# Interleaving the layer-output transposes with the three-product matmul steps on the tensor engine

A Trainium2 kernel in raw Bass, reviewed for correctness before it was run.

## The reference

~~~python
import numpy as np
import jax
import jax.numpy as jnp
def _softmax(x, axis=-1):
    return jax.nn.softmax(x, axis=axis)
def _gelu(x):
    return jax.nn.gelu(x, approximate=True)
def _silu(x):
    return jax.nn.silu(x)
def _sigmoid(x):
    return jax.nn.sigmoid(x)
def _layernorm(x, axis=-1, eps=1e-05):
    m = jnp.mean(x, axis=axis, keepdims=True)
    v = jnp.var(x, axis=axis, keepdims=True)
    return (x - m) / jnp.sqrt(v + eps)
def _scatter_add(tgt, idx, src, axis=0):
    return tgt.at[idx].add(src)
def _segment_sum(src, seg, n):
    return jax.ops.segment_sum(src, seg, n)
kernel_name = 'mk_rec_standalone_d1_rec_r8_7edb0b'
def setup_inputs(seed: int=0):
    np.random.seed(seed)
    _w = jnp.asarray
    def _rec_inputs():
        import jax
        import jax.numpy as jnp
        _rk = jax.random.key(seed)
        r_x = -0.000520686 + 1.00062 * jax.random.normal(jax.random.fold_in(_rk, 1), (512, 2, 1024), jnp.float32)
        return r_x
    r_x = _rec_inputs()
    def _L0_rec_setup():
        import jax, jax.numpy as jnp
        import numpy as np
        B, L, D, F = (1024, 2, 1024, 4096)
        key = jax.random.key(seed)
        k1, k2, k3 = jax.random.split(key, 3)
        scale = 1.0 / np.sqrt(D)
        x = jax.random.normal(k1, (B, L, D), dtype=jnp.float32)
        W_enc = jax.random.normal(k2, (L, D, F), dtype=jnp.float32) * scale
        b_enc = jnp.zeros((F,), dtype=jnp.float32)
        W_dec = jax.random.normal(k3, (L, F, D), dtype=jnp.float32) * scale
        b_dec = jnp.zeros((L, D), dtype=jnp.float32)
        return {'x': x, 'W_enc': W_enc, 'b_enc': b_enc, 'W_dec': W_dec, 'b_dec': b_dec}
    _L0_rec_all = _L0_rec_setup()
    _L0_rec_in = {k: v for k, v in _L0_rec_all.items() if k in ('W_enc', 'b_enc', 'W_dec', 'b_dec')}
    del _L0_rec_all
    return {'r_x': r_x, 'L0_rec_W_enc': _L0_rec_in['W_enc'], 'L0_rec_b_enc': _L0_rec_in['b_enc'], 'L0_rec_W_dec': _L0_rec_in['W_dec'], 'L0_rec_b_dec': _L0_rec_in['b_dec']}
def reference(r_x, L0_rec_W_enc, L0_rec_b_enc, L0_rec_W_dec, L0_rec_b_dec):
    import jax
    import jax.numpy as jnp
    def _L0_rec_ref(x, W_enc, b_enc, W_dec, b_dec):
        import jax, jax.numpy as jnp
        import numpy as np
        B, L, D, F = (1024, 2, 1024, 4096)
        f = jax.nn.relu(jnp.einsum('bld,ldf->bf', x, W_enc) + b_enc)
        x_hat = jnp.einsum('bf,lfd->bld', f, W_dec) + b_dec
        return x_hat
    y = _L0_rec_ref(r_x, L0_rec_W_enc, L0_rec_b_enc, L0_rec_W_dec, L0_rec_b_dec)
    return y
_drawn_inputs = setup_inputs
def setup_inputs(seed=0):
    import zlib
    import numpy as np
    out = dict(_drawn_inputs(seed))
    spreads = {'L0_rec_b_enc': (0.0, 0.1), 'L0_rec_b_dec': (0.0, 0.1)}
    factors = {}
    for name, (base, spread) in spreads.items():
        noise = np.random.default_rng([zlib.crc32(name.encode()), seed]).standard_normal(out[name].shape)
        drawn = base * np.exp(spread * noise) if base else spread * noise
        out[name] = jnp.asarray(drawn.astype(out[name].dtype))
    for name, factor in factors.items():
        out[name] = (out[name] * factor).astype(out[name].dtype)
    return out
~~~

## The kernel before

This version passed the check below.

~~~python
from contextlib import ExitStack
import concourse.bass as bass
from concourse import mybir
def autoencoder_kernel(nc, xT, w_enc, b_enc, w_dec, b_dec, outT):
    F32 = mybir.dt.float32
    F32R = mybir.dt.float32r
    ACT = mybir.ActivationFunctionType
    ALU = mybir.AluOpType
    P = 128
    K, B = xT.shape
    LAYERS, F, D = w_dec.shape
    HB = B // 2
    C = 512
    PAIRS = 8
    RAW = 4
    WARM = 12
    assert LAYERS == 2 and K == 2 * PAIRS * P and B == 512 and D == 2 * C and F == 8 * C
    RUNS = [("enc1", True, [0, 1, 2, 3], 0), ("enc2", False, [0, 1, 2, 3], 0), ("dec1", False, [0, 1], 0),
            ("dec2", True, [0, 1], 0), ("dec3", True, [1, 0], PAIRS), ("dec4", False, [1, 0], PAIRS)]
    CHUNKS = [(r, kind, four, c, base) for r, (kind, four, cs, base) in enumerate(RUNS) for c in cs]
    UNBROKEN = 11
    EMPTIED = [0 if n == UNBROKEN else 1 for n in range(len(CHUNKS))]
    STEPS = len(CHUNKS) * PAIRS
    RUN_FIRST = [PAIRS * next(n for n, ch in enumerate(CHUNKS) if ch[0] == r) for r in range(len(RUNS))]
    RUN_LAST = [PAIRS * max(n for n, ch in enumerate(CHUNKS) if ch[0] == r) for r in range(len(RUNS))]
    FOUR = [CHUNKS[s // PAIRS][2] for s in range(STEPS)]
    BLOCKS = []
    for s in range(STEPS):
        before = BLOCKS[-1][1] if s else 0
        BLOCKS.append((before + 2, before + (4 if FOUR[s] else 3)))
    COPIES = {"enc1": 3, "enc2": 0, "dec1": 3, "dec2": 2, "dec3": 2, "dec4": 0}
    SUMS = {"enc1": 3, "enc2": 4, "dec1": 0, "dec2": 2, "dec3": 2, "dec4": 4}
    FOLDS = {"enc1": 0, "enc2": 0, "dec1": 0, "dec2": 5, "dec3": 5, "dec4": 0}
    FOLDED = [16 * sum(FOLDS[ch[1]] * e for ch, e in zip(CHUNKS[:n], EMPTIED))
              for n in range(len(CHUNKS) + 1)]
    COPIED = [sum(COPIES[ch[1]] * e for ch, e in zip(CHUNKS[:n], EMPTIED)) for n in range(len(CHUNKS) + 1)]
    SUMMED = [sum(SUMS[ch[1]] * e for ch, e in zip(CHUNKS[:n], EMPTIED)) for n in range(len(CHUNKS) + 1)]
    FREES = {"enc1": [(True, 1), (True, 2), (True, 3), (False, 1)],
             "enc2": [(False, 2), (False, 3), (False, 4)],
             "dec4": [(False, 2), (False, 3), (False, 4)],
             "dec1": [(True, 1), (True, 2), (True, 3)],
             "dec2": [(True, 1), (True, 2), (False, 1), (False, 2)],
             "dec3": [(True, 1), (True, 2), (False, 1), (False, 2)]}
    def by_dma(s):
        return 4 <= s < PAIRS
    def dve_sums_of(s):
        if by_dma(s):
            return 2
        return 3 if FOUR[s] else 1
    W_SUMS = [0]
    for s in range(STEPS):
        W_SUMS.append(W_SUMS[-1] + dve_sums_of(s))
    TILE_STEP = [1, 2, 3, 4, 5, 5, 6, 6]
    TILED = [n for n, ch in enumerate(CHUNKS)
             if n and (CHUNKS[n - 1][1] == "enc2" or CHUNKS[n - 1][1] == "dec4")]
    def form_step(r, i):
        return i - 1 if r == 0 else RUN_LAST[r - 1] + 2 + (11 * i + 3) // 7
    FORMS_AT = {}
    for r in range(len(RUNS)):
        for i in range(PAIRS):
            FORMS_AT.setdefault(form_step(r, i), []).append((r, i))
    w_enc = w_enc.rearrange("l d f -> (l d) f").rearrange("(i p h) f -> i h p f", h=2, p=P)
    x_pairs = xT.rearrange("(i p h) b -> p i h b", h=2, p=P)
    with ExitStack() as ctx:
        def sbuf(name, shape, dt=F32):
            return ctx.enter_context(nc.sbuf_tensor(name, shape, dt))
        def sem(name):
            return ctx.enter_context(nc.semaphore(name))
        place = sbuf("place", [P, 76, HB])
        forms = sbuf("forms", [P, PAIRS, 2, 4, HB], F32R)
        w_raw = sbuf("w_raw", [P, RAW, 4 * C])
        w_split = sbuf("w_split", [P, 2, 2, 2, 2 * C], F32R)
        s_sum = sbuf("s_sum", [P, 2, HB])
        ident = sbuf("ident", [P, P])
        zeros = sbuf("zeros", [P, C], mybir.dt.bfloat16)
        b_enc_sb = sbuf("b_enc_sb", [P, F // P])
        b_dec_sb = sbuf("b_dec_sb", [P, LAYERS * D // P])
        sums = ctx.enter_context(nc.psum_tensor("sums", [P, 8, C], F32))
        w_loaded = [sem(f"w_loaded{s}") for s in range(RAW)]
        w_summed = [sem(f"w_summed{s}") for s in range(RAW)]
        x_loaded = [sem(f"x_loaded{i}") for i in range(PAIRS + 1)]
        piece_loaded = [sem(f"piece_loaded{i}") for i in range(3)]
        begun_hi = sem("begun_hi")
        begun_lo = sem("begun_lo")
        bias_loaded = sem("bias_loaded")
        zeros_set = sem("zeros_set")
        ident_set = sem("ident_set")
        w_sums_done = sem("w_sums_done")
        hi_done = sem("hi_done")
        lo_done = sem("lo_done")
        form_begun = sem("form_begun")
        form_summed = sem("form_summed")
        form_hi = sem("form_hi")
        form_lo = sem("form_lo")
        multiplied = sem("multiplied")
        copied = sem("copied")
        summed = sem("summed")
        folded = sem("folded")
        transposed = sem("transposed")
        tile_out = sem("tile_out")
        tail_out = [sem("tail_out_act"), sem("tail_out_dve")]
        stored = sem("stored")
        T_PLACE = 72
        X_PLACE = [56, 60, 64, 68, 0, 4, T_PLACE, 48]
        X_AGAIN = 0
        def pair_place(r, i):
            if r < 2:
                return (X_AGAIN if r == 1 and i == PAIRS - 1 else X_PLACE[i]), 2
            q = i + RUNS[r][3]
            return (q // 4) * 16 + (q % 4) * 2, 8
        def whole(block):
            return place[:, block:block + 4, :].rearrange("p (m h) b -> p m (h b)", m=2)
        def out_place(n):
            _, kind, _, c, _ = CHUNKS[n]
            if kind in ("enc1", "enc2"):
                a, b = 8 * (1 + 2 * c), 8 * (2 + 2 * c)
                return a, b, a + 4, b + 4
            if c == 0:
                return 64, T_PLACE, 20, 68
            return 0, 8, 12, 4
        V_PLACE, U2, U3 = 16, 24, 28
        OUT_PLACE = 32
        TAIL_BANK = [6, 7, 0, 1, 2, 3, 6, 7]
        def w_pos(s, p, n=1):
            return w_raw[:, s % RAW, p * C:(p + n) * C]
        def split(s, q, part):
            n = 2 if q == 0 or FOUR[s] else 1
            return w_split[:, s % 2, q, part, 0:n * C]
        def banks(p):
            return sums[:, 2 * p:2 * p + 2, :]
        def form_counts(r, i):
            return r * PAIRS + i + 1
        block = ctx.enter_context(nc.Block())
        def store_tile(queue, e, t):
            row = e * D + t * P
            src = OUT_PLACE + e * 16 + 2 * t
            queue.dma_start(outT[row:row + P, :], place[:, src:src + 2, :]).then_inc(stored, 16)
        @block.sync
        def _(sp):
            def load_w(s):
                _, kind, four, c, base = CHUNKS[s // PAIRS]
                i = s % PAIRS + base
                if kind in ("enc1", "enc2"):
                    cols = slice(c * 2 * C, (c + 1) * 2 * C)
                    top, low = w_enc[i, 0, :, cols], w_enc[i, 1, :, cols]
                else:
                    row = (i // 4) * 8 * P + (i % 4) * P
                    top, low = w_dec[c, row:row + P, :], w_dec[c, row + 4 * P:row + 5 * P, :]
                if s >= RAW:
                    sp.wait_ge(lo_done, 2 * (s - RAW + 1))
                if four:
                    sp.dma_start(w_pos(s, 0, 2), top).then_inc(w_loaded[s % RAW], 16)
                    sp.dma_start(w_pos(s, 2, 2), low).then_inc(w_loaded[s % RAW], 16)
                else:
                    sp.dma_start(w_pos(s, 0), top[:, C:2 * C]).then_inc(w_loaded[s % RAW], 16)
                    sp.dma_start(w_pos(s, 1, 2), low).then_inc(w_loaded[s % RAW], 16)
            def load_x(i, block, loaded):
                sp.dma_start(whole(block), x_pairs[:, i, :, :]).then_inc(loaded, 16)
            def store(e):
                for t in range(8):
                    if e == 1:
                        sp.wait_ge(tile_out, 32 + t + 1)
                    else:
                        sp.wait_ge(tail_out[t % 2], t // 2 + (1 if t < 4 else 3))
                    if e == 1 or t not in (4, 6):
                        store_tile(sp, e, t)
            first_x = whole(X_PLACE[0])
            sp.dma_start(first_x[:, 0, :], x_pairs[:, 0, 0, :]).then_inc(piece_loaded[0], 16)
            sp.dma_start(w_pos(0, 0), w_enc[0, 0, :, 0:C]).then_inc(piece_loaded[1], 16)
            sp.dma_start(first_x[:, 1, :], x_pairs[:, 0, 1, :]).then_inc(x_loaded[0], 16)
            sp.dma_start(w_pos(0, 1), w_enc[0, 0, :, C:2 * C]).then_inc(piece_loaded[2], 16)
            sp.dma_start(w_pos(0, 3), w_enc[0, 1, :, C:2 * C]).then_inc(w_loaded[0], 16)
            sp.dma_start(w_pos(0, 2), w_enc[0, 1, :, 0:C]).then_inc(w_loaded[0], 16)
            for s in range(1, RAW):
                load_x(s, X_PLACE[s], x_loaded[s])
                load_w(s)
            sp.dma_start(b_enc_sb[:], b_enc).then_inc(bias_loaded, 16)
            sp.dma_start(b_dec_sb[:], b_dec).then_inc(bias_loaded, 16)
            for s in range(RAW, PAIRS):
                load_x(s, X_PLACE[s], x_loaded[s])
                load_w(s)
            again = form_step(1, 4) + RAW
            for s in range(PAIRS, STEPS):
                load_w(s)
                if s == again:
                    sp.wait_ge(form_lo, form_counts(1, 4))
                    load_x(PAIRS - 1, X_AGAIN, x_loaded[PAIRS])
            store(1)
            store(0)
            sp.wait_ge(stored, 16 * 16)
        @block.gpsimd
        def _(pool):
            nc.gpsimd.memset(ident[:], 0.0).then_inc(ident_set, 1)
            pool.wait_ge(ident_set, 1)
            nc.gpsimd.affine_select(out=ident[:], in_=ident[:], compare_op=ALU.not_equal, fill=1.0,
                                    base=0, pattern=[[-1, P]], channel_multiplier=1).then_inc(ident_set, 1)
            for s in range(PAIRS):
                if by_dma(s):
                    pool.wait_ge(w_loaded[s % RAW], 32 * (s // RAW + 1))
                    pool.dma_start(w_pos(s, 1), w_pos(s, 0),
                                   accum_op=ALU.add).then_inc(w_summed[s % RAW], 16)
            def fold(dst, src):
                pool.dma_start(whole(dst), whole(src), accum_op=ALU.add).then_inc(folded, 16)
            for n, (_, kind, _, _, _) in enumerate(CHUNKS):
                if not FOLDS[kind] or not EMPTIED[n]:
                    continue
                y11, y12, y21, y22 = out_place(n)
                pool.wait_ge(copied, COPIED[n + 1])
                fold(y11, U2)
                pool.wait_ge(summed, SUMMED[n + 1])
                fold(U3, V_PLACE)
                fold(y21, V_PLACE)
                pool.wait_ge(folded, FOLDED[n] + 48)
                fold(y12, U3)
                fold(y22, U3)
        @block.scalar
        def _(act):
            def hi(s, q):
                act.wait_ge(w_loaded[s % RAW], 32 * (s // RAW + 1))
                if by_dma(s):
                    act.wait_ge(w_summed[s % RAW], 16)
                if q or not by_dma(s):
                    act.wait_ge(w_sums_done, W_SUMS[s + 1])
                if s >= 2:
                    act.wait_ge(multiplied, BLOCKS[s - 2][q])
                n = 2 if q == 0 or FOUR[s] else 1
                nc.scalar.copy(split(s, q, 0), w_pos(s, 2 * q, n)).then_inc(hi_done, 1)
            def form_his(r, i):
                at, kh = pair_place(r, i)
                if r < 2:
                    act.wait_ge(x_loaded[PAIRS if r == 1 and i == PAIRS - 1 else i], 16)
                else:
                    act.wait_ge(tile_out, 16 if r < 4 else 32)
                if r > 0:
                    act.wait_ge(multiplied, BLOCKS[RUN_LAST[r - 1] + i][1])
                if RUNS[r][1]:
                    nc.scalar.copy(forms[:, i, 0, 0:3:2, :],
                                   place[:, at:at + kh + 2:kh + 1, :]).then_inc(form_hi, 1)
                    act.wait_ge(form_summed, form_counts(r, i))
                    nc.scalar.copy(forms[:, i, 0, 1:4:2, :], s_sum[:]).then_inc(form_hi, 1)
                else:
                    nc.scalar.copy(forms[:, i, 0, 1, :], place[:, at + kh, :]).then_inc(form_hi, 1)
                    act.wait_ge(form_summed, form_counts(r, i))
                    nc.scalar.copy(forms[:, i, 0, 0:3:2, :], s_sum[:]).then_inc(form_hi, 1)
            def copy_out(n, k):
                kind = CHUNKS[n][1]
                y11, y12, y21, y22 = out_place(n)
                if kind == "enc1":
                    dst, p = [(y11, 0), (y12, 1), (y21, 2)][k]
                    if n >= 2:
                        act.wait_ge(form_lo, form_counts(0, 7) if n == 2 else form_counts(1, 3))
                elif kind == "dec1":
                    dst, p = [(y22, 0), (y11, 1), (y12, 2)][k]
                    if n == 8:
                        act.wait_ge(transposed, 32)
                    else:
                        act.wait_ge(form_lo, form_counts(3, 3))
                else:
                    dst, p = [(U2, 0), (U3, 1)][k]
                    act.wait_ge(form_lo, form_counts(3, PAIRS - 1))
                    act.wait_ge(summed, SUMMED[n])
                    act.wait_ge(folded, FOLDED[n])
                act.wait_ge(multiplied, BLOCKS[n * PAIRS + PAIRS - 1][0] - 2 + p + 1)
                negative = kind != "enc1" and dst in (y22, U3)
                nc.scalar.activation(whole(dst), banks(p), ACT.Copy,
                                     scale=-1.0 if negative else 1.0).then_inc(copied, 1)
            def tile(t):
                c, j = t // 8, t % 8
                act.wait_ge(transposed, t + 1)
                src = sums[:, 6 + t % 2, :]
                if c < 4:
                    if t == 0:
                        act.wait_ge(bias_loaded, 32)
                        act.wait_ge(form_lo, form_counts(1, PAIRS - 1))
                    at = 16 * c + 2 * j
                    col = c * 8 + j
                    nc.scalar.activation(place[:, at:at + 2, :], src, ACT.Relu,
                                         bias=b_enc_sb[:, col:col + 1]).then_inc(tile_out, 1)
                else:
                    if t == 32:
                        act.wait_ge(form_lo, form_counts(5, PAIRS - 1))
                    at = OUT_PLACE + 16 + 2 * j
                    col = D // P + j
                    nc.scalar.activation(place[:, at:at + 2, :], src, ACT.Identity,
                                         bias=b_dec_sb[:, col:col + 1]).then_inc(tile_out, 1)
            at, kh = pair_place(0, 0)
            act.wait_ge(piece_loaded[0], 16)
            nc.scalar.copy(forms[:, 0, 0, 0, :], place[:, at, :]).then_inc(begun_hi, 1)
            act.wait_ge(piece_loaded[1], 16)
            nc.scalar.copy(split(0, 0, 0)[:, 0:C], w_pos(0, 0)).then_inc(begun_hi, 1)
            act.wait_ge(x_loaded[0], 16)
            nc.scalar.copy(forms[:, 0, 0, 2, :], place[:, at + kh + 1, :]).then_inc(form_hi, 1)
            act.wait_ge(form_summed, 1)
            nc.scalar.copy(forms[:, 0, 0, 1:4:2, :], s_sum[:]).then_inc(form_hi, 1)
            act.wait_ge(w_sums_done, 1)
            nc.scalar.copy(split(0, 0, 0)[:, C:2 * C], w_pos(0, 1)).then_inc(hi_done, 1)
            for s in range(STEPS):
                n, k = s // PAIRS, s % PAIRS
                if s:
                    hi(s, 0)
                emptied = n > 0 and EMPTIED[n - 1]
                if emptied and k == 1 and COPIES[CHUNKS[n - 1][1]] > 2:
                    copy_out(n - 1, 2)
                hi(s, 1)
                if emptied and k == 0 and COPIES[CHUNKS[n - 1][1]] > 1:
                    copy_out(n - 1, 0)
                    copy_out(n - 1, 1)
                for r, i in FORMS_AT.get(s, ()):
                    form_his(r, i)
                for m in TILED:
                    for j in range(8):
                        if s == m * PAIRS + TILE_STEP[j] + 2:
                            tile(TILED.index(m) * 8 + j)
            for j in range(8):
                if TILE_STEP[j] + 2 >= PAIRS:
                    tile(32 + j)
            def last_tile(j, half, ready):
                act.wait_ge(transposed, 40 + ready)
                b = slice(0, 2) if half is None else slice(half, half + 1)
                at = OUT_PLACE + 2 * j
                src = sums[:, TAIL_BANK[j], :].rearrange("p (h b) -> p h b", h=2)
                nc.scalar.activation(place[:, at + b.start:at + b.stop, :], src[:, b, :], ACT.Identity,
                                     bias=b_dec_sb[:, j:j + 1]).then_inc(tail_out[0], 1)
            last_tile(0, None, 1)
            last_tile(2, None, 3)
            last_tile(4, 1, 5)
            last_tile(6, 1, 7)
            last_tile(4, 0, 9)
            last_tile(6, 0, 11)
            act.wait_ge(tail_out[0], 5)
            store_tile(act, 0, 4)
            act.wait_ge(tail_out[0], 6)
            store_tile(act, 0, 6)
        @block.vector
        def _(dve):
            def add(out, a, b, op=ALU.add):
                return nc.vector.tensor_tensor(out, a, b, op)
            def w_sums(s):
                first = W_SUMS[s]
                dve.wait_ge(w_loaded[s % RAW], 32 * (s // RAW + 1))
                if by_dma(s):
                    dve.wait_ge(w_summed[s % RAW], 16)
                else:
                    dst, src = (1, 0) if FOUR[s] else (0, 2)
                    add(w_pos(s, dst), w_pos(s, dst), w_pos(s, src)).then_inc(w_sums_done, 1)
                    if not FOUR[s]:
                        return
                    first += 1
                    dve.wait_ge(w_sums_done, first)
                add(w_pos(s, 3), w_pos(s, 3), w_pos(s, 1)).then_inc(w_sums_done, 1)
                dve.wait_ge(w_sums_done, first + 1)
                add(w_pos(s, 2), w_pos(s, 2), w_pos(s, 3)).then_inc(w_sums_done, 1)
            def lo(s, q):
                dve.wait_ge(hi_done, 2 * s + q + 1)
                n = 2 if q == 0 or FOUR[s] else 1
                add(split(s, q, 1), w_pos(s, 2 * q, n), split(s, q, 0).bitcast(F32),
                    ALU.subtract).then_inc(lo_done, 1)
            def form_sums(r, i):
                at, kh = pair_place(r, i)
                if r < 2:
                    dve.wait_ge(x_loaded[PAIRS if r == 1 and i == PAIRS - 1 else i], 16)
                else:
                    dve.wait_ge(tile_out, 16 if r < 4 else 32)
                if r or i:
                    dve.wait_ge(form_lo, form_counts(r, i) - 1)
                if RUNS[r][1]:
                    add(s_sum[:, 0, :], place[:, at + kh + 1, :], place[:, at + 1, :],
                        ALU.subtract).then_inc(form_begun, 1)
                    dve.wait_ge(form_begun, form_counts(r, i))
                    add(s_sum[:, 1, :], s_sum[:, 0, :], place[:, at, :]).then_inc(form_summed, 1)
                else:
                    add(s_sum[:], place[:, at:at + kh + 1:kh, :], place[:, at + 1:at + kh + 2:kh, :],
                        ALU.subtract).then_inc(form_begun, 1)
                    dve.wait_ge(form_begun, form_counts(r, i))
                    add(s_sum[:, 1, :], s_sum[:, 1, :], s_sum[:, 0, :],
                        ALU.subtract).then_inc(form_summed, 1)
            def form_lo_direct(r, i):
                at, kh = pair_place(r, i)
                dve.wait_ge(form_hi, 2 * form_counts(r, i) - 1)
                if RUNS[r][1]:
                    add(forms[:, i, 1, 0:3:2, :], place[:, at:at + kh + 2:kh + 1, :],
                        forms[:, i, 0, 0:3:2, :].bitcast(F32), ALU.subtract)
                else:
                    add(forms[:, i, 1, 1, :], place[:, at + kh, :],
                        forms[:, i, 0, 1, :].bitcast(F32), ALU.subtract)
            def form_lo_sums(r, i):
                dve.wait_ge(form_hi, 2 * form_counts(r, i))
                which = slice(1, 4, 2) if RUNS[r][1] else slice(0, 3, 2)
                dve.wait_ge(form_summed, form_counts(r, i))
                add(forms[:, i, 1, which, :], s_sum[:], forms[:, i, 0, which, :].bitcast(F32),
                    ALU.subtract).then_inc(form_lo, 1)
            def take_out(n, k):
                kind = CHUNKS[n][1]
                y11, y12, y21, y22 = (whole(at) for at in out_place(n))
                u2, v = whole(U2), whole(V_PLACE)
                ready = BLOCKS[n * PAIRS + PAIRS - 1][0] - 2
                before = SUMMED[n]
                sub = ALU.subtract
                if k == 1 and before:
                    dve.wait_ge(summed, before)
                if kind == "enc1":
                    dve.wait_ge(copied, COPIED[n] + k)
                    if k == 1:
                        dve.wait_ge(multiplied, ready + 4)
                        op = add(y22, banks(3), y11, sub)
                    elif k == 2:
                        dve.wait_ge(summed, before + 1)
                        op = add(y12, y22, y12, sub)
                    else:
                        op = add(y21, y21, y22, sub)
                elif kind in ("enc2", "dec4"):
                    if n < len(CHUNKS) - 1:
                        dve.wait_ge(multiplied, ready + (1 if k <= 2 else k - 1))
                    else:
                        dve.wait_ge(multiplied, BLOCKS[STEPS - 3][1] + 2 * (1 if k <= 2 else k - 1))
                    if kind == "dec4":
                        dve.wait_ge(folded, FOLDED[n])
                    if k == 1:
                        op = add(y22, y12 if kind == "enc2" else y22, banks(0), sub)
                    elif k == 2 and kind == "enc2":
                        op = add(y21, y21, banks(0))
                    elif k == 2:
                        op = add(y21, banks(0), y21, sub)
                    elif k == 3:
                        op = add(y11, y11, banks(1))
                    else:
                        op = add(y12, y12, banks(2))
                else:
                    first = kind == "dec2" or n == UNBROKEN + 1
                    if k == 1:
                        dve.wait_ge(copied, COPIED[n])
                        dve.wait_ge(folded, FOLDED[n])
                        dve.wait_ge(multiplied, ready + 3)
                        op = add(y21, y22 if first else y21, banks(2), sub)
                    else:
                        dve.wait_ge(copied, COPIED[n + 1])
                        dve.wait_ge(multiplied, ready + 4)
                        op = add(v, banks(3), u2, sub)
                op.then_inc(summed, 1)
            nc.vector.memset(zeros[:], 0.0).then_inc(zeros_set, 1)
            at, kh = pair_place(0, 0)
            dve.wait_ge(begun_hi, 1)
            add(forms[:, 0, 1, 0, :], place[:, at, :], forms[:, 0, 0, 0, :].bitcast(F32),
                ALU.subtract).then_inc(begun_lo, 1)
            dve.wait_ge(begun_hi, 2)
            add(split(0, 0, 1)[:, 0:C], w_pos(0, 0), split(0, 0, 0)[:, 0:C].bitcast(F32),
                ALU.subtract).then_inc(begun_lo, 1)
            form_sums(0, 0)
            dve.wait_ge(piece_loaded[2], 16)
            add(w_pos(0, 1), w_pos(0, 1), w_pos(0, 0)).then_inc(w_sums_done, 1)
            dve.wait_ge(form_hi, 1)
            add(forms[:, 0, 1, 2, :], place[:, at + kh + 1, :], forms[:, 0, 0, 2, :].bitcast(F32),
                ALU.subtract)
            form_lo_sums(0, 0)
            dve.wait_ge(hi_done, 1)
            add(split(0, 0, 1)[:, C:2 * C], w_pos(0, 1), split(0, 0, 0)[:, C:2 * C].bitcast(F32),
                ALU.subtract).then_inc(lo_done, 1)
            dve.wait_ge(w_loaded[0], 32)
            dve.wait_ge(w_sums_done, 1)
            add(w_pos(0, 3), w_pos(0, 3), w_pos(0, 1)).then_inc(w_sums_done, 1)
            dve.wait_ge(w_sums_done, 2)
            add(w_pos(0, 2), w_pos(0, 2), w_pos(0, 3)).then_inc(w_sums_done, 1)
            for s in range(STEPS):
                n, k = s // PAIRS, s % PAIRS
                kind = CHUNKS[n - 1][1] if n and EMPTIED[n - 1] else None
                if k == 1 and kind in ("enc2", "dec4"):
                    for m in range(1, 5):
                        take_out(n - 1, m)
                if k == 1 and kind in ("dec2", "dec3"):
                    take_out(n - 1, 1)
                for r, i in FORMS_AT.get(s, ()):
                    form_sums(r, i)
                late = s < PAIRS or k == 1 and kind in ("dec2", "dec3")
                if s + 1 < STEPS and not late:
                    w_sums(s + 1)
                if s:
                    lo(s, 0)
                if k == 1 and kind in ("dec2", "dec3"):
                    take_out(n - 1, 2)
                if k == 1 and kind == "enc1":
                    take_out(n - 1, 1)
                lo(s, 1)
                if late:
                    w_sums(s + 1)
                for r, i in FORMS_AT.get(s, ()):
                    form_lo_direct(r, i)
                    form_lo_sums(r, i)
                if k == 1 and kind == "enc1":
                    take_out(n - 1, 2)
                    take_out(n - 1, 3)
            def last_tile(j, half, ready):
                dve.wait_ge(transposed, 40 + ready)
                b = slice(0, 2) if half is None else slice(half, half + 1)
                at = OUT_PLACE + 2 * j
                src = sums[:, TAIL_BANK[j], :].rearrange("p (h b) -> p h b", h=2)
                nc.vector.tensor_scalar(place[:, at + b.start:at + b.stop, :], src[:, b, :],
                                        b_dec_sb[:, j:j + 1], None, ALU.add).then_inc(tail_out[1], 1)
            def last_sum(m):
                dve.wait_ge(multiplied, BLOCKS[STEPS - 3][1] + 5 + m)
                y12 = whole(out_place(len(CHUNKS) - 1)[1])[:, m, :]
                add(y12, y12, sums[:, 4 + m, :]).then_inc(summed, 1)
            for m in range(1, 4):
                take_out(len(CHUNKS) - 1, m)
            last_sum(0)
            last_tile(1, None, 2)
            last_tile(3, None, 4)
            last_tile(5, 1, 6)
            last_tile(7, 1, 8)
            last_sum(1)
            last_tile(5, 0, 10)
            last_tile(7, 0, 12)
        @block.tensor
        def _(pe):
            def multiply(s, products, rows=(0, 1), signal=True):
                n, k = s // PAIRS, s % PAIRS
                r, kind, four, c, _ = CHUNKS[n]
                if n * PAIRS == RUN_FIRST[r] and s > 0:
                    pe.wait_ge(form_lo, form_counts(r, k))
                for p in products:
                    q = p // 2
                    if s == 0 and p == 0:
                        pe.wait_ge(begun_lo, 2)
                    elif s == 0 and p == 1:
                        pe.wait_ge(form_lo, 1)
                        pe.wait_ge(lo_done, 1)
                    elif p % 2 == 0:
                        pe.wait_ge(hi_done, 2 * s + q + 1)
                        pe.wait_ge(lo_done, 2 * s + q + 1)
                    begins = k == 0 and n != UNBROKEN + 1
                    if begins and n > 0:
                        old = FREES[CHUNKS[n - 1][1]]
                        if p < len(old):
                            copy, number = old[p]
                            if copy:
                                pe.wait_ge(copied, COPIED[n - 1] + number)
                            else:
                                pe.wait_ge(summed, SUMMED[n - 1] + number)
                        elif kind == "dec2":
                            pe.wait_ge(tile_out, 32)
                    cols = slice((p % 2) * C, (p % 2 + 1) * C)
                    w_hi, w_lo = split(s, q, 0)[:, cols], split(s, q, 1)[:, cols]
                    for m in rows:
                        out = sums[:, 2 * p + m, :]
                        v_hi = forms[:, k, 0, p, m * P:(m + 1) * P]
                        v_lo = forms[:, k, 1, p, m * P:(m + 1) * P]
                        nc.tensor.matmul(out, v_hi, w_hi, start=k == 0 and n != UNBROKEN + 1, stop=False)
                        nc.tensor.matmul(out, v_lo, w_hi, start=False, stop=False)
                        last = nc.tensor.matmul(out, v_hi, w_lo, start=False,
                                                stop=k == PAIRS - 1 and n != UNBROKEN)
                    if signal:
                        last.then_inc(multiplied, 1)
            def transpose(n, j, bank, blocks=(0, 1, 2, 3), signal=True):
                y11, y12, y21, y22 = out_place(n)
                top, low = (y11, y21) if j < 4 else (y12, y22)
                for b in blocks:
                    at = (top if b < 2 else low) + (b % 2) * 2 + (j % 4) // 2
                    src = place[:, at, (j % 2) * P:(j % 2 + 1) * P]
                    last = nc.tensor.transpose(sums[:, bank, b * P:(b + 1) * P], src, ident[:])
                if signal:
                    last.then_inc(transposed, 1)
            pe.wait_ge(zeros_set, 1)
            for _ in range(WARM):
                nc.tensor.matmul(sums[:, 7, :], zeros[:, 0:P], zeros[:], start=True, stop=True)
            for s in range(STEPS):
                n, k = s // PAIRS, s % PAIRS
                if s < STEPS - 2:
                    multiply(s, range(4 if FOUR[s] else 3))
                elif s == STEPS - 2:
                    multiply(s, [0])
                    multiply(s + 1, [0])
                if n in TILED:
                    for j in range(8):
                        if TILE_STEP[j] == k:
                            t = TILED.index(n) * 8 + j
                            if t == 0:
                                pe.wait_ge(ident_set, 2)
                            if j == 0:
                                pe.wait_ge(summed, SUMMED[n])
                            if t >= 2:
                                pe.wait_ge(tile_out, t - 1)
                            transpose(n - 1, j, 6 + t % 2)
            n = len(CHUNKS) - 1
            multiply(STEPS - 2, [1])
            multiply(STEPS - 1, [1])
            multiply(STEPS - 2, [2], rows=[0], signal=False)
            multiply(STEPS - 1, [2], rows=[0])
            multiply(STEPS - 2, [2], rows=[1], signal=False)
            pe.wait_ge(summed, SUMMED[n] + 3)
            for j in range(4):
                if j < 2:
                    pe.wait_ge(tile_out, 38 + j + 1)
                transpose(n, j, TAIL_BANK[j])
            for j in range(4, 8):
                if j >= 6:
                    pe.wait_ge(tail_out[j % 2], 1)
                transpose(n, j, TAIL_BANK[j], blocks=[2, 3])
            multiply(STEPS - 1, [2], rows=[1])
            pe.wait_ge(summed, SUMMED[n] + 4)
            for j in range(4, 8):
                pe.wait_ge(tail_out[j % 2], j // 2 + 1)
                transpose(n, j, TAIL_BANK[j], blocks=[0], signal=False)
            pe.wait_ge(summed, SUMMED[n] + 5)
            for j in range(4, 8):
                transpose(n, j, TAIL_BANK[j], blocks=[1])
def kernel(r_x, L0_rec_W_enc, L0_rec_b_enc, L0_rec_W_dec, L0_rec_b_dec):
    import numpy as np
    import concourse.bacc as bacc
    from concourse.bass_utils import run_bass_kernel_spmd
    x, w_enc, b_enc, w_dec, b_dec = (np.asarray(a) for a in (
        r_x, L0_rec_W_enc, L0_rec_b_enc, L0_rec_W_dec, L0_rec_b_dec))
    batch, layers, width = x.shape
    arrays = {
        "xT": np.ascontiguousarray(x.reshape(batch, layers * width).T),
        "w_enc": np.ascontiguousarray(w_enc),
        "b_enc": np.ascontiguousarray(b_enc.reshape(-1, 128).T),
        "w_dec": np.ascontiguousarray(w_dec),
        "b_dec": np.ascontiguousarray(b_dec.reshape(-1, 128).T),
    }
    nc = bacc.Bacc("TRN2", target_bir_lowering=False, num_devices=1)
    args = [nc.dram_tensor(name, a.shape, mybir.dt.from_np(a.dtype), kind="ExternalInput").ap()
            for name, a in arrays.items()]
    out = nc.dram_tensor("outT", (layers * width, batch), mybir.dt.float32, kind="ExternalOutput").ap()
    autoencoder_kernel(nc, *args, out)
    result = run_bass_kernel_spmd(nc, [arrays], core_ids=[0])
    outT = result.results[0]["outT"]
    return np.ascontiguousarray(outT.T).reshape(batch, layers, width)
~~~

## The change

The transposes that turn a finished chunk into output tiles used to run as a group after each step's matmuls. This version spreads them through the step: `multiply` takes the step's `tiles` and issues one 128-by-128 block after each of the first two matmuls of every row. A new helper `transpose_block` carries the waits of the old loop on a tile's first block and signals `transposed` on its fourth. The order of tiles, their PSUM banks 6 and 7 and the semaphore counts seen by the scalar engine are meant to stay as they were.

~~~diff
--- before.py
+++ after.py
@@ -510,9 +510,10 @@
             last_tile(5, 0, 10)
             last_tile(7, 0, 12)
         @block.tensor
         def _(pe):
-            def multiply(s, products, rows=(0, 1), signal=True):
+            def multiply(s, products, rows=(0, 1), signal=True, tiles=()):
+                done = 0
                 n, k = s // PAIRS, s % PAIRS
                 r, kind, four, c, _ = CHUNKS[n]
                 if n * PAIRS == RUN_FIRST[r] and s > 0:
                     pe.wait_ge(form_lo, form_counts(r, k))
@@ -543,13 +544,29 @@
                         out = sums[:, 2 * p + m, :]
                         v_hi = forms[:, k, 0, p, m * P:(m + 1) * P]
                         v_lo = forms[:, k, 1, p, m * P:(m + 1) * P]
                         nc.tensor.matmul(out, v_hi, w_hi, start=k == 0 and n != UNBROKEN + 1, stop=False)
+                        if done < 4 * len(tiles):
+                            transpose_block(n - 1, tiles[done // 4], done % 4)
+                            done += 1
                         nc.tensor.matmul(out, v_lo, w_hi, start=False, stop=False)
+                        if done < 4 * len(tiles):
+                            transpose_block(n - 1, tiles[done // 4], done % 4)
+                            done += 1
                         last = nc.tensor.matmul(out, v_hi, w_lo, start=False,
                                                 stop=k == PAIRS - 1 and n != UNBROKEN)
                     if signal:
                         last.then_inc(multiplied, 1)
+            def transpose_block(n, j, b):
+                t = TILED.index(n + 1) * 8 + j
+                if b == 0:
+                    if t == 0:
+                        pe.wait_ge(ident_set, 2)
+                    if j == 0:
+                        pe.wait_ge(summed, SUMMED[n + 1])
+                    if t >= 2:
+                        pe.wait_ge(tile_out, t - 1)
+                transpose(n, j, 6 + t % 2, [b], b == 3)
             def transpose(n, j, bank, blocks=(0, 1, 2, 3), signal=True):
                 y11, y12, y21, y22 = out_place(n)
                 top, low = (y11, y21) if j < 4 else (y12, y22)
                 for b in blocks:
@@ -562,24 +579,14 @@
             for _ in range(WARM):
                 nc.tensor.matmul(sums[:, 7, :], zeros[:, 0:P], zeros[:], start=True, stop=True)
             for s in range(STEPS):
                 n, k = s // PAIRS, s % PAIRS
+                tiles = [j for j in range(8) if n in TILED and TILE_STEP[j] == k]
                 if s < STEPS - 2:
-                    multiply(s, range(4 if FOUR[s] else 3))
+                    multiply(s, range(4 if FOUR[s] else 3), tiles=tiles)
                 elif s == STEPS - 2:
-                    multiply(s, [0])
+                    multiply(s, [0], tiles=tiles)
                     multiply(s + 1, [0])
-                if n in TILED:
-                    for j in range(8):
-                        if TILE_STEP[j] == k:
-                            t = TILED.index(n) * 8 + j
-                            if t == 0:
-                                pe.wait_ge(ident_set, 2)
-                            if j == 0:
-                                pe.wait_ge(summed, SUMMED[n])
-                            if t >= 2:
-                                pe.wait_ge(tile_out, t - 1)
-                            transpose(n - 1, j, 6 + t % 2)
             n = len(CHUNKS) - 1
             multiply(STEPS - 2, [1])
             multiply(STEPS - 1, [1])
             multiply(STEPS - 2, [2], rows=[0], signal=False)
~~~

## The check

The check is the build for the chip, then a run in the instruction-level simulator with its race detector on. The run must end, and the outputs must be finite and agree with the reference within bounds. The ways it can end:

A. it passes
B. a data race: two accesses to the same memory (SBUF, PSUM or DRAM) that nothing orders, a PSUM bank conflict among them
C. a semaphore race: a wait that different increments can meet, or an increment or clear that is not ordered with a wait and can change what the wait sees
D. deadlock or hang: instructions wait on each other for ever, whether the build finds the cycle, the simulator stops, or the run times out
E. NaN or inf turns up in an output or on the way
F. wrong values: finite, but they differ from the reference by more than the check allows
G. a read of memory that was never written or still holds another tile's data, or an access out of bounds
H. the build refuses the kernel: no space, an operand or instruction that the hardware rules do not allow, or a check of the builder such as low-precision accumulation
I. the chip stops the program with an error

## The review, before the run

**Slots against blocks (least trusted).** The old loop always issued every tile of a step. Now a block is issued only if `multiply` reaches an insertion point. Each (product, row) pair has two, guarded by `if done < 4 * len(tiles)`, and nothing flushes a remainder.

`TILED` is [5, 6, 7, 8, 15], all three-product chunks. A full step has 3 × 2 × 2 = 12 points. `TILE_STEP` gives one tile (4 blocks) at k = 1..4 and two tiles (8 blocks) at k = 5 and 6, so full steps fit.

STEPS is 128, and s = 126 is n = 15, k = 6, with tiles [6, 7]. It takes the branch `multiply(s, [0], tiles=tiles)`: one product, two rows, 4 points for 8 blocks. Tile j = 6 (t = 38) is issued. Tile j = 7 (t = 39) never is, because `done` is local and the later calls for step 126 pass no tiles.

**Effect on `transposed`.** The loop now gives 39 increments, not 40. The tail runs as follows.
- ACT `tile(38)` waits for 39 and passes, so `tile_out` is 39. PE's tail j = 0 waits for `tile_out` 39, transposes into bank 6 and raises `transposed` to 40.
- ACT `tile(39)` waits for 40, is released by that wrong transpose and copies bank 7, which still holds tile 37. `tile_out` becomes 40.
- Tail j = 1..3 raise the count to 41, 42, 43. The half tiles j = 4..7 raise it to 44, 45, 46, 47. The waits on `tail_out[j % 2]` ≥ 1 for j = 6 and 7 are met by `last_tile(0, None, 1)` at 41 and `last_tile(1, None, 2)` at 42.
- DVE `last_tile(7, 1, 8)` waits for 48. The count is 47.
- PE continues to the block-0 loop, whose transposes have `signal=False`. Its j = 4, 5, 6 waits pass. At j = 7, `pe.wait_ge(tail_out[j % 2], j // 2 + 1)` needs `tail_out[1]` ≥ 4, and the fourth increment is that same `last_tile(7, 1, 8)`.

PE waits for DVE and DVE for PE. ACT stops at `last_tile(4, 0, 9)`, which needs 49, and SP never reaches 16 stores. Even without this cycle the total would be 39 + 12 = 51 against the final wait of 52.

**Whether something fails earlier.**
- Bank 7 under the stale `tile(39)`: its last writer was t = 37, ordered by earlier `transposed` counts, and PE rewrites it only after `tile_out` 40. No race. The values are finite and written; the run stops before comparison.
- The other tail reads come one increment late, so each bank was complete before it is read. Rewrites still wait on `tail_out`.
- `transposed` is incremented only by PE in program order, so no increments compete.

**Waits moved inside a step.** At k = 1 the wait on `SUMMED[n + 1]` (n is the finished chunk) needs only the previous chunk's products. DVE runs those `take_out` calls before `lo(s, 0)`, which the step's first matmul already needs. For k = 6, tiles 4 and 5 are copied at ACT step 7, whose `hi` needs `multiplied` only through step 5. For k = 3, ACT step 3 needs step 1. No cycle forms in earlier chunks, nor at s = 126 for tile 6.

**PSUM accumulation.** Products use banks 0–5 and transposes use 6 and 7. By the Trainium skill's "PSUM — Partial Sum Buffer", a start flag clears bits only in its own bank, so interleaving leaves open sums alone.

**SBUF overlap.** Tile j = 4 overwrites y11 only after tiles 0–3 are transposed, because block order is unchanged. Safe.

**Names and shapes.** `transpose_block` is called only after its definition; `n - 1` with `TILED.index(n + 1)` gives the old t; `b == 3` signals once per tile. Safe. Dtypes and operands are unchanged, so the build has nothing new to refuse.

Chances: A 2%, B 2%, C 1%, D 91%, E 0.5%, F 2%, G 1%, H 0.3%, I 0.2%.

Forecast: D.

## The result

The version deadlocked.

~~~text
DeadlockException: Deadlock detected!
simulate(): machine quiescent with 21 timeline(s) still parked — deadlock:
  core 0 I-1948: parked on SemWait { wait: SyncWait { sync_type: semaphore, id: 136, ant_name: Some("transposed"), wait_mode: sem_ge_imm, wait_value: Some(49), wait_reg: None }, receive_overhead_ns: 8 }
  core 0 I-1950: parked on DeviceAcquire { device: Engine { engine: Activation, component: WAIT_STAGE }, role: OTHER, parts: DeviceParts { mask: 65535, mode: 0 } }
  core 0 I-1952: parked on DeviceAcquire { device: Engine { engine: Activation, component: WAIT_STAGE }, role: OTHER, parts: DeviceParts { mask: 65535, mode: 0 } }
  core 0 I-3589: parked on SemWait { wait: SyncWait { sync_type: semaphore, id: 136, ant_name: Some("transposed"), wait_mode: sem_ge_imm, wait_value: Some(48), wait_reg: None }, receive_overhead_ns: 7 }
  core 0 I-3591: parked on DeviceAcquire { device: Engine { engine: DVE, component: WAIT_STAGE }, role: OTHER, parts: DeviceParts { mask: 65535, mode: 0 } }
  core 0 I-3593: parked on DeviceAcquire { device: Engine { engine: DVE, component: WAIT_STAGE }, role: OTHER, parts: DeviceParts { mask: 65535, mode: 0 } }
  core 0 I-3595: parked on DeviceAcquire { device: Engine { engine: DVE, component: WAIT_STAGE }, role: OTHER, parts: DeviceParts { mask: 65535, mode: 0 } }
  core 0 I-472: parked on SemWait { wait: SyncWait { sync_type: semaphore, id: 138, ant_name: Some("tail_out_act"), wait_mode: sem_ge_imm, wait_value: Some(5), wait_reg: None }, receive_overhead_ns: 0 }
  core 0 I-7147: parked on DeviceAcquire { device: Engine { engine: PE, component: WAIT_STAGE }, role: OTHER, parts: DeviceParts { mask: 65535, mode: 0 } }
  core 0 I-7147: parked on SemWait { wait: SyncWait { sync_type: semaphore, id: 139, ant_name: Some("tail_out_dve"), wait_mode: sem_ge_imm, wait_value: Some(4), wait_reg: None }, receive_overhead_ns: 29 }
  core 0 I-7149: parked on DeviceAcquire { device: Engine { engine: PE, component: WAIT_STAGE }, role: OTHER, parts: DeviceParts { mask: 65535, mode: 0 } }
  core 0 I-7150: parked on DeviceAcquire { device: Engine { engine: PE, component: WAIT_STAGE }, role: OTHER, parts: DeviceParts { mask: 65535, mode: 0 } }
  core 0 I-7151: parked on DeviceAcquire { device: Engine { engine: PE, component: WAIT_STAGE }, role: OTHER, parts: DeviceParts { mask: 65535, mode: 0 } }
  core 0 I-7152: parked on DeviceAcquire { device: Engine { engine: PE, component: WAIT_STAGE }, role: OTHER, parts: DeviceParts { mask: 65535, mode: 0 } }
[cut]
~~~

## The repair

A later version passed the same check. Against the failing version:

~~~diff
--- before.py
+++ after.py
@@ -580,12 +580,18 @@
                 nc.tensor.matmul(sums[:, 7, :], zeros[:, 0:P], zeros[:], start=True, stop=True)
             for s in range(STEPS):
                 n, k = s // PAIRS, s % PAIRS
-                tiles = [j for j in range(8) if n in TILED and TILE_STEP[j] == k]
+                woven = n in TILED and n < len(CHUNKS) - 1
                 if s < STEPS - 2:
-                    multiply(s, range(4 if FOUR[s] else 3), tiles=tiles)
+                    multiply(s, range(4 if FOUR[s] else 3),
+                             tiles=[j for j in range(8) if woven and TILE_STEP[j] + 1 == k])
                 elif s == STEPS - 2:
-                    multiply(s, [0], tiles=tiles)
+                    multiply(s, [0])
                     multiply(s + 1, [0])
+                if n in TILED and not woven:
+                    for j in range(8):
+                        if TILE_STEP[j] == k:
+                            for b in range(4):
+                                transpose_block(n - 1, j, b)
             n = len(CHUNKS) - 1
             multiply(STEPS - 2, [1])
             multiply(STEPS - 1, [1])
~~~

## Why

**The fault.** The change turns "issue every tile of this step" into "issue a block wherever `multiply` offers a place". Each pass of `for m in rows` offers two places, each guarded by `if done < 4 * len(tiles)`. Nothing issues what is left over when `multiply` returns, and `done` is local to the call.

All chunks in `TILED` (5, 6, 7, 8 and 15) have three products, so a full step has 3 × 2 × 2 = 12 places for at most 8 blocks. Step 126 (`STEPS - 2`, chunk 15, k = 6) takes `multiply(s, [0], tiles=tiles)`, with 1 × 2 × 2 = 4 places. `TILE_STEP` gives that step tiles 6 and 7, which is 8 blocks. Tile 6 (t = 38) is issued and tile 7 (t = 39) never is.

**From there to the message.** The step loop leaves `transposed` at 39, one short of 40.
- On PE the tail transposes j = 0..3 raise it to 43, and the half tiles j = 4..7 raise it to 47.
- PE then enters the block-0 loop, which uses `signal=False`. The next increments of `transposed` come only in the block-1 loop after it.
- ACT `tile(39)` is released by the tail's j = 0 transpose, so `tile_out` still reaches 40.
- DVE passes `last_tile(1, None, 2)`, `last_tile(3, None, 4)` and `last_tile(5, 1, 6)`, which makes three increments of `tail_out[1]`. `last_tile(7, 1, 8)` then waits for 48 before its own increment.

In PE's order, the wait at j = 7 for `tail_out[1]` ≥ 4 stands before the increment that would make 48. In DVE's order, the wait for 48 stands before the fourth `tail_out[1]` increment. So PE waits for DVE and DVE for PE.

The message prints both ends: `tail_out_dve` with `wait_value: Some(4)` on PE's I-7147, and `transposed` with `wait_value: Some(48)`. The wait for 49 is ACT's `last_tile(4, 0, 9)`, held up behind PE. The wait on `tail_out_act` for 5 fits SP's wait at t = 4 in `store(0)` (ACT issues that tile's store itself), since ACT's own wait for 5 stands behind its wait for 49.

**The repair.** Two parts remove the fault.
- `woven` is false for the last chunk, so its tiles no longer depend on places inside `multiply`.
- The loop under `if n in TILED and not woven:` issues four blocks for every tile of the step through `transpose_block`, with the old waits on block 0 and one signal on block 3.

Step 126 therefore issues tiles 6 and 7, the loop total is 40, and every wait in the tail meets its intended transpose. This is a cure: the missing work is done again, and the stale copy made by `tile(39)` goes with it.

`TILE_STEP[j] + 1 == k` delays the woven tiles of chunks 5 to 8 by one step. Those chunks already had enough places, and the failing run got past them, so the delay is not part of the cure for this deadlock. It does make separate handling of the last chunk necessary: with the delay, tiles 6 and 7 would fall on step 127, which neither branch serves. Leaving steps 120 to 125 unwoven is likewise more than the count requires.

**Not settled.** Keeping the weaving everywhere and issuing only the leftover blocks after `multiply(s, [0], tiles=tiles)` should also restore the count; this is not run. The message is cut, and it does not show whether the undelayed weaving would otherwise have passed.

## On a chip

It would do harm on a chip too: the counts come from the code, no engine supplies the missing increment, and the Trainium skill's "Debugging Trainium Hangs" names unsatisfiable semaphore waits as a usual cause of kernel hangs. By the code, `tile(39)` would also copy the old contents of bank 7 before the hang, and SP would issue the store of that tile. No chip run is shown.

## The review in hindsight

The review was right. What decided it was setting places against blocks separately for each call shape: "one product, two rows, 4 points for 8 blocks". It did not stop at the full steps, where 12 places are plenty.

It then carried the lost increment forward instead of assuming that the first wait on the missing tile would hang. It saw that the tail's first transpose stands in for tile 39, that the count ends at 47, and that DVE's wait for 48 and PE's wait for `tail_out[1]` ≥ 4 close the cycle. The message shows these two waits and ACT's wait for 49.

On SP it said only that the 16 stores are never reached. The message lets one go further: SP fits the parked wait on `tail_out_act` for 5, its wait at t = 4 in `store(0)`. That does not alter the cause.

## What to carry to other kernels

When work is moved from its own loop into slots inside another loop, count slots against items for every way the host routine is called, the shortened calls at the end above all. Check that leftovers are issued after the loop, or that an assertion forbids them. When one increment goes missing, follow the count onward: later increments can release the wrong waits, and a hang can then show far from the lost work.
